# A change to a kernel

A Trainium2 kernel in raw Bass. Each change is traced through the code before it is run; then its result is given, and at the end why.

## The inputs

The reference program's inputs, by name, type and shape:

~~~text
x: float32 [4, 256, 512]
ctx_4096: float32 [4, 1601, 512]
mask_BxSxS2_ff0: float32 [4, 256, 1601]
L0_xattn_wq: float32 [512, 4096]
L0_xattn_wk: float32 [512, 1024]
L0_xattn_wv: float32 [512, 1024]
L0_xattn_wo: float32 [4096, 512]
L0_ffn_gate: float32 [8, 16]
L0_ffn_kernel: float32 [512, 512]
L0_ffn_bias: float32 [512]
L0_ffn_lora_A: float32 [16, 32, 512]
L0_ffn_lora_B: float32 [16, 512, 32]
L0_ffn_lora_A_shared: float32 [32, 512]
L0_ffn_lora_B_shared: float32 [512, 32]
~~~

## The kernel

This version passes the check below. Parts that the changes do not touch are left out, as marked.

~~~python
from contextlib import ExitStack
import concourse.bass as bass
import concourse.mybir as mybir
from concourse.alu_op_type import AluOpType as ALU
F32 = mybir.dt.float32
F32R = mybir.dt.float32r
ACT = mybir.ActivationFunctionType
AX = mybir.AxisListType
P = 128
BATCH, SQ, DM = 4, 256, 512
SK = 1601
HEADS, KVH, DH = 32, 8, 128
HPG = HEADS // KVH
DC = DM // P
QT = SQ // P
NT = BATCH * QT
HW = HPG * P
SKP = SK + 1
KTILES = -(-SK // P)
KREM = SK - (KTILES - 1) * P
KCH = [(0, 402, 402), (402, 400, 400), (802, 400, 400), (1202, 400, 399)]
NCH = len(KCH)
SCH = HPG * NCH
PARTS = [(0, 0), (0, 1), (1, 0)]
RING = 3
TV, TH = -(-KTILES // 4), KTILES + 1
TG = TV + 2 * TH
LORAS, RANK = 16, 32
EPS = 1e-5
# ... lines 30 to 34 left out
    PAIRS = KVH // 2
    with ExitStack() as ctx:
        sb = lambda name, shape, dt=F32: ctx.enter_context(nc.sbuf_tensor(name, shape, dt))
        ps = lambda name: ctx.enter_context(nc.psum_tensor(name, [P, 512], F32))
        ident = sb("q_ident", [P, P])
        xt = sb("q_x", [P, NT, DM])
        xn = sb("q_norm", [P, NT, DM])
        stats = sb("q_stats", [P, NT, 6])
        mean_var = sb("q_mean_var", [P, NT, 2])
        var_eps = sb("q_var_eps", [P, NT])
        minus_half = sb("q_minus_half", [P, NT])
        rstd = sb("q_rstd", [P, NT])
        cos_t = sb("q_cos", [P, 512])
        sin_t = sb("q_sin", [P, 512])
        xT_hl = sb("q_xT_hl", [P, 2, DC, NT * P], F32R)
        w_raw = sb("q_w_raw", [P, 2, DC, HW])
        w_hl = sb("q_w_hl", [P, 2, 2, DC, HW], F32R)
# ... lines 52 to 56 left out
        x_in, tab_in = sem("q_x_in"), sem("q_tab_in")
        w_in = [sem(f"q_w_in{i}") for i in range(2)]
        ident_set, ident_done, half_set = sem("q_ident_set"), sem("q_ident_done"), sem("q_half_set")
        stat_done, aggr_done, veps_done = sem("q_stat_done"), sem("q_aggr_done"), sem("q_veps_done")
        rstd_done, xn_done = sem("q_rstd_done"), sem("q_xn_done")
        t_filled, t_hi, t_lo = sem("q_t_filled"), sem("q_t_hi"), sem("q_t_lo")
        w_hi, w_lo = sem("q_w_hi"), sem("q_w_lo")
# ... lines 64 to 68 left out
        block = ctx.enter_context(nc.Block())
        @block.sync
        def _(sp):
            sp.dma_start(xt[:, :, :], x.rearrange("b (t p) d -> p (b t) d", p=P)).then_inc(x_in, 16)
            sp.dma_start(cos_t[:, :], cos_q).then_inc(tab_in, 16)
            sp.dma_start(sin_t[:, :], sin_q).then_inc(tab_in, 16)
            for s in range(2):
                sp.dma_start(w_raw[:, s, :, :], wq_v[:, :, s * HW:(s + 1) * HW]).then_inc(w_in[s], 16)
            def store(group, s):
                sp.wait_ge(q_lo, (group + 1) * CH + LO_CREDIT)
                sp.dma_start(q_scratch[bass.ds(group, 1), :, :, :].rearrange("o n p w -> p (o n) w").bitcast(F32),
                             q_out[:, s, :, :, :].rearrange("p n h w -> p n (h w)").bitcast(F32)).then_inc(q_stored[s], 16)
            with sp.Fori(0, PAIRS - 1) as pair:
                for s in range(2):
                    group = pair * 2 + s
                    sp.wait_ge(w_lo, group + 1)
                    sp.dma_start(w_raw[:, s, :, :], wq_v[:, :, bass.ds((group + 2) * HW, HW)]).then_inc(w_in[s], 16)
                    store(group, s)
            for s in range(2):
                store(KVH - 2 + s, s)
            for s in range(2):
                sp.wait_ge(q_stored[s], 16 * (PAIRS + 1))
# ... lines 91 to 123 left out
        def _(act):
            for s in range(2):
                act.sem_inc(q_stored[s], 16)
            def weights_hi(group, s, turn):
                act.wait_ge(w_in[s], 16 * (turn + 1))
                act.wait_ge(q_filled, (group - 1) * CH + FILLED_CREDIT)
                act.activation(w_hl[:, s, 0, :, :], w_raw[:, s, :, :], ACT.Copy).then_inc(w_hi, 1)
            def queries_hi(pair, s, last=False):
                group = pair * 2 + s
                act.wait_ge(q_stored[s], 16 * (pair + 1))
                for c in range(CH):
                    hh, tc = divmod(c, 2)
                    if c == CH // 2 and not last:
                        weights_hi(group + 1, 1 - s, pair + s)
                    act.wait_ge(q_sum, group * CH + c + 1)
                    act.activation(q_out[:, s, tc * 4:tc * 4 + 4, 0, hh * P:(hh + 1) * P],
                                   rot[:, c % 2, :].rearrange("p (n q) -> p n q", q=P), ACT.Copy).then_inc(q_hi, 1)
            weights_hi(0, 0, 0)
            for n in range(NT):
                act.wait_ge(t_filled, n + 1)
                act.activation(xT_hl[:, 0, :, n * P:(n + 1) * P],
                               t_bank[n % 2][:, :].rearrange("p (c q) -> p c q", q=P), ACT.Copy).then_inc(t_hi, 1)
            with act.Fori(0, PAIRS - 1) as pair:
                for s in range(2):
                    queries_hi(pair, s)
            queries_hi(PAIRS - 1, 0)
            queries_hi(PAIRS - 1, 1, last=True)
# ... lines 151 to 185 left out
        def _(pe):
            pe.sem_inc(q_filled, FILLED_CREDIT)
            pe.wait_ge(ident_done, 1)
            for n in range(NT):
                pe.wait_ge(xn_done, n + 1)
                if n >= 2:
                    pe.wait_ge(t_lo, n - 1)
                for c in range(DC):
                    last = pe.transpose(t_bank[n % 2][:, c * P:(c + 1) * P], xn[:, n, c * P:(c + 1) * P], ident[:, :])
                last.then_inc(t_filled, 1)
            pe.wait_ge(t_lo, NT)
            with pe.Fori(0, PAIRS) as pair:
                for s in range(2):
                    group = pair * 2 + s
                    pe.wait_ge(w_lo, group + 1)
                    for c in range(CH):
                        hh, tc = divmod(c, 2)
                        bank = q_bank[c % 4]
                        pe.wait_ge(q_mul, group * CH + c - 3 + MUL_CREDIT)
                        steps = [(a, b, k) for a, b in PARTS for k in range(DC)]
                        for a, b, k in steps:
                            last = pe.matmul(bank[:, :], w_hl[:, s, a, k, hh * P:(hh + 1) * P],
                                             xT_hl[:, b, k, tc * 512:(tc + 1) * 512],
                                             start=(a, b, k) == steps[0], stop=(a, b, k) == steps[-1])
                        last.then_inc(q_filled, 1)
def attention_stage(nc, sem, ctx_t, mask, wk, wv, cos_k, sin_k, q_scratch, o_scratch):
    with ExitStack() as ctx:
        sb = lambda name, shape, dt=F32: ctx.enter_context(nc.sbuf_tensor(name, shape, dt))
        ps = lambda name: ctx.enter_context(nc.psum_tensor(name, [P, 512], F32))
        ident = sb("a_ident", [P, P])
# ... lines 216 to 220 left out
        w_raw = sb("a_w_raw", [P, DC, DH])
# ... lines 222 to 244 left out
        ident_set, ident_done = sem("a_ident_set"), sem("a_ident_done")
# ... lines 246 to 250 left out
        w_in = sem("a_w_in")
        wk_hi, wk_lo, wv_hi, wv_lo = sem("a_wk_hi"), sem("a_wk_lo"), sem("a_wv_hi"), sem("a_wv_lo")
        p_filled, vT_done = sem("a_p_filled"), sem("a_vT_done")
        k_mul, k_sum, k_hi, k_lo = sem("a_k_mul"), sem("a_k_sum"), sem("a_k_hi"), sem("a_k_lo")
# ... lines 255 to 263 left out
        VOFF = [TV, 0]
# ... lines 265 to 269 left out
        EXP_PARTS = [(0, 802), (802, SK)]
# ... lines 271 to 291 left out
        block = ctx.enter_context(nc.Block())
        @block.sync
        def _(sp):
# ... lines 295 to 299 left out
            def load_w(w, g):
                sp.dma_start(w_raw[:, :, :], w.rearrange("(c p) n -> p c n", p=P)[:, :, bass.ds(g * DH, DH)]).then_inc(w_in, 16)
# ... lines 302 to 326 left out
            def head(b, g, hg, kind):
                T = t_base(hg)
# ... lines 329 to 361 left out
        def _(pool):
# ... lines 363 to 387 left out
            def head(b, g, hg, kind):
                T = t_base(hg)
# ... lines 390 to 401 left out
        def _(act):
# ... lines 403 to 411 left out
            def high(n, T, t, i):
                act.wait_ge(t_filled, T + i + 1)
                bank, j = t_bank[i % RING], i - VOFF[t]
                if j < -1:
                    act.activation(v_hl[:, 0, 4 * i:4 * i + 4, :], bank[:, :].rearrange("p (j d) -> p j d", d=DH),
                                   ACT.Copy).then_inc(t_hi, 1)
                elif j == -1:
                    act.activation(v_hl[0:KREM, 0, KTILES - 1, :], bank[0:KREM, 0:DH], ACT.Copy).then_inc(t_hi, 1)
                elif j < KTILES:
                    if j >= RING:
                        act.wait_ge(pv_done, n * KTILES + j - RING + 1)
                    rows = key_rows(j)
                    act.activation(pT_hl[0:rows, j % RING, 0, :], bank[0:rows, :], ACT.Copy).then_inc(t_hi, 1)
                else:
                    act.activation(inv_rows[:, :], bank[:, :], ACT.Copy).then_inc(t_hi, 1)
            def half(n, T, t, more, next_b, done=0):
# ... lines 428 to 460 left out
            def head(b, g, hg, kind):
                T = t_base(hg)
# ... lines 463 to 470 left out
        def _(dve):
            def read_scores(n, t, k):
                u, c = divmod(k, NCH)
                start, _, width = KCH[c]
# ... lines 475 to 482 left out
            def context(b, q):
                c, start, real = piece(q)
                dve.wait_ge(ctx_hi, b * PIECES + q + 1)
                dve.tensor_tensor(out=ctxT_hl[:, 1, c, start:start + real], in0=ctx_raw[:, q % 2, 0:real],
                                  in1=ctxT_hl[:, 0, c, start:start + real].bitcast(F32), op=ALU.subtract).then_inc(ctx_lo, 1)
            def low(T, t, i):
                dve.wait_ge(t_hi, T + i + 1)
                bank, j = t_bank[i % RING], i - VOFF[t]
                if j < -1:
                    high, dst = v_hl[:, 0, 4 * i:4 * i + 4, :], v_hl[:, 1, 4 * i:4 * i + 4, :]
                    src = bank[:, :].rearrange("p (j d) -> p j d", d=DH)
                elif j == -1:
                    high, dst = (v_hl[0:KREM, h, KTILES - 1, :] for h in range(2))
                    src = bank[0:KREM, 0:DH]
                else:
                    high, dst = (pT_hl[0:key_rows(j), j % RING, h, :] for h in range(2))
                    src = bank[0:key_rows(j), :]
                dve.tensor_tensor(out=dst, in0=src, in1=high.bitcast(F32), op=ALU.subtract).then_inc(t_lo, 1)
            def half(n, T, t, more, hg, b, next_b, done=0):
                for i in range(done, 2):
                    low(T, t, i)
                if more:
                    dve.wait_ge(mask_in[1 - t], 16 * ((next_b if t == 1 and next_b is not None else b) + 1))
                for i in range(STEPS[t]):
# ... lines 507 to 511 left out
                    if t == 0 and next_b is not None and i < PIECES:
                        context(next_b, i)
                    if i == SUM_AT:
                        dve.wait_ge(exp_done, (n + 1) * HPG * 2)
                        dve.tensor_tensor(out=row_sum[:, :], in0=part_sum[:, t, :, 0], in1=part_sum[:, t, :, 1],
                                          op=ALU.add).then_inc(sum_done, 1)
# ... lines 518 to 524 left out
            def keys(hg, T=None):
                for c, (start, width, _) in enumerate(KCH):
                    i = hg * NCH + c
                    if c == NCH - 1 and T is not None:
                        low(T, 1, 0)
                        low(T, 1, 1)
                    bank, r = p_bank[c % 2], c % 2
                    dve.wait_ge(p_filled, hg * 2 * NCH + c + 1)
                    if T is not None or c >= 2:
                        dve.wait_ge(k_lo, i - 1)
                    cols = slice(start, start + width)
                    dve.tensor_tensor(out=rot[0:64, r, 0:width], in0=bank[64:128, 0:width], in1=sin_t[64:128, cols], op=ALU.mult)
                    dve.tensor_tensor(out=rot[64:128, r, 0:width], in0=bank[0:64, 0:width], in1=sin_t[0:64, cols], op=ALU.mult)
                    dve.tensor_tensor(out=straight[:, r, 0:width], in0=bank[:, 0:width], in1=cos_t[:, cols], op=ALU.mult).then_inc(k_mul, 1)
                    dve.wait_ge(k_mul, i + 1)
                    dve.tensor_tensor(out=rot[:, r, 0:width], in0=rot[:, r, 0:width], in1=straight[:, r, 0:width],
                                      op=ALU.add).then_inc(k_sum, 1)
            def prologue():
                dve.sem_inc(s_read, READ_CREDIT)
                dve.sem_inc(t_lo, TURN_CREDIT)
# ... lines 545 to 551 left out
            def head(b, g, hg, kind):
                T = t_base(hg)
                next_b = b + 1 if kind == "next batch" else None
                half(hg * 2, T, 0, True, hg, b, next_b)
                if kind != "end":
                    keys(hg + 1, T + TV + TH)
                half(hg * 2 + 1, T + TV + TH, 1, kind != "end", hg, b, next_b, done=2 if kind != "end" else 0)
            over_heads(dve, prologue, head)
        @block.tensor
        def _(pe):
            def project(w_hl, bank, start, width):
                steps = [(a, b, k) for a, b in PARTS for k in range(DC)]
                for a, b, k in steps:
                    last = pe.matmul(bank[:, 0:width], w_hl[:, a, k, :], ctxT_hl[:, b, k, start:start + width],
                                     start=(a, b, k) == steps[0], stop=(a, b, k) == steps[-1])
                last.then_inc(p_filled, 1)
            def keys(hg, b, T=None):
                pe.wait_ge(wk_lo, hg + 1)
                pe.wait_ge(ctx_lo, (b + 1) * PIECES)
                for c, (start, width, _) in enumerate(KCH):
                    if c == NCH - 1 and T is not None:
# ... lines 573 to 577 left out
            def values(hg):
                pe.wait_ge(wv_lo, hg + 1)
                for c, (start, width, _) in enumerate(KCH):
# ... lines 581 to 585 left out
            def scores(n, t, k):
                u, c = divmod(k, NCH)
                start, width, _ = KCH[c]
                pe.wait_ge(s_read, n * SCH + k - 1 + READ_CREDIT)
                for i, (a, b) in enumerate(PARTS):
                    last = pe.matmul(s_bank[k % 2][:, 0:width], qT_hl[:, t, a, u * P:(u + 1) * P],
                                     kT_hl[:, b, start:start + width], start=i == 0, stop=i == 2)
                last.then_inc(s_filled, 1)
            def fill(n, T, t, i, hg):
                pe.wait_ge(t_lo, T + max(0, i - RING + 1))
                bank, j = t_bank[i % RING], i - VOFF[t]
                if j < 0:
                    tiles = range(4 * i, min(4 * i + 4, KTILES))
                    pe.wait_ge(vT_done, hg * NCH + sum(start < (tiles[-1] + 1) * P for start, _, _ in KCH))
                    for v in tiles:
                        rows = key_rows(v)
                        last = pe.transpose(bank[0:rows, (v % 4) * P:(v % 4 + 1) * P], vT[:, v * P:v * P + rows], ident[:, :])
                elif j < KTILES:
                    if j == 0:
                        pe.wait_ge(exp_done, (n + 1) * HPG * 2)
                    rows = key_rows(j)
                    for u in range(HPG):
                        last = pe.transpose(bank[0:rows, u * P:(u + 1) * P], probs[:, t, u, j * P:j * P + rows], ident[:, :])
                else:
                    pe.wait_ge(wide_done, n + 1)
                    for u in range(HPG):
                        last = pe.transpose(bank[:, u * P:(u + 1) * P], inv_wide[:, u, :], ident[:, :])
                last.then_inc(t_filled, 1)
            def half(n, T, t, more, hg, done=0):
                for i in range(done, 2):
                    fill(n, T, t, i, hg)
                for i in range(STEPS[t]):
                    if i + 2 <= STEPS[t]:
                        fill(n, T, t, i + 2, hg)
                    if more:
                        for k in chunks_at[t][i]:
                            if k == 0:
                                pe.wait_ge(q_in[1 - t], 16 * (hg + 1 + t))
                            if t == 1 and k < NCH:
                                pe.wait_ge(k_lo, (hg + 1) * NCH + k + 1)
                            scores(n + 1, 1 - t, k)
                    j = i - VOFF[t]
                    if j >= 0:
                        rows = key_rows(j)
                        pe.wait_ge(t_lo, T + i + 1)
                        for p, (a, b) in enumerate(PARTS):
                            last = pe.matmul(o_bank[:, :], v_hl[0:rows, a, j, :], pT_hl[0:rows, j % RING, b, :],
                                             start=j == 0 and p == 0, stop=j == KTILES - 1 and p == 2)
                        last.then_inc(pv_done, 1)
            def prologue():
                pe.sem_inc(t_filled, TURN_CREDIT)
                pe.wait_ge(ident_done, 1)
                pe.wait_ge(pad_set, 1)
                keys(0, 0)
                pe.wait_ge(q_in[0], 16)
                pe.wait_ge(k_lo, NCH)
                for k in range(SCH):
                    scores(0, 0, k)
            def head(b, g, hg, kind):
                T = t_base(hg)
                values(hg)
                half(hg * 2, T, 0, True, hg)
                if kind != "end":
# ... lines 649 to 656 stand in the diff
        w_hl = sb("p_w_hl", [P, 2, 2, HPG, DM], F32R)
# ... lines 658 to 795 stand in the diff
        def _(pool):
            pool.memset(ident[:, :], 0.0).then_inc(ident_set, 1)
            pool.memset(minus_half[:, :], -0.5).then_inc(half_set, 1)
# ... lines 799 to 846 stand in the diff
                dve.tensor_copy(diag[rows, :], ident[rows, rows]).then_inc(diag_done, 1)
            dve.wait_ge(diag_done, APK)
            dve.wait_ge(gates_in, 16 * APK)
# ... lines 850 to 931 stand in the diff
        sem = lambda name: ctx.enter_context(nc.semaphore(name))
        q_scratch = nc.dram_tensor("q_scratch", (KVH, NT, P, 2 * HW), F32R, kind="Internal").ap()
# ... lines 934 to 942 stand in the diff
    angle = np.arange(SKP, dtype=f)[None, :] * inv_freq[:, None]
    cos, sin = np.cos(angle.astype(np.float64)), np.sin(angle.astype(np.float64))
    cos, sin = np.concatenate([cos, cos]), np.concatenate([sin, -sin])
    scale = 1.0 / np.sqrt(float(DH))
    q = lambda a: np.tile(a[:, :SQ] * scale, (1, 512 // SQ)).astype(f)
    return q(cos), q(sin), cos.astype(f), sin.astype(f)
_INS = ["x", "ctx_4096", "mask_BxSxS2_ff0", "L0_xattn_wq", "L0_xattn_wk", "L0_xattn_wv", "L0_xattn_wo",
        "L0_ffn_gate", "L0_ffn_kernel", "L0_ffn_bias", "L0_ffn_lora_A", "L0_ffn_lora_B",
        "L0_ffn_lora_A_shared", "L0_ffn_lora_B_shared"]
_TABLES = ["cos_q", "sin_q", "cos_k", "sin_k"]
def kernel(**inputs):
    import numpy as np
    import concourse.bacc as bacc
    from concourse.bass_utils import run_bass_kernel_spmd
    nc = bacc.Bacc("TRN2", target_bir_lowering=False, num_devices=1)
# ... lines 958 to 960 left out
    for name, a in named:
        arrays[f"in_{name}"] = a
        args.append(nc.dram_tensor(f"in_{name}", a.shape, mybir.dt.from_np(a.dtype), kind="ExternalInput").ap())
    args.append(nc.dram_tensor("out", (BATCH, SQ, DM), F32, kind="ExternalOutput").ap())
    program(nc, *args)
    r = run_bass_kernel_spmd(nc, [arrays], core_ids=[0])
    return r.results[0]["out"]
~~~

## The check

Each version is built for the chip and then run in the instruction-level simulator with its race detector on. The run must end, and the outputs must be finite and agree with the reference within bounds. A version can fail by a data race, a semaphore race, a deadlock, NaN or inf, wrong values, a read of memory that it has not written, or a refusal by the build. The simulator fills memory that was never written with NaN and refuses most reads of bytes that still belong to an earlier tile.

## Change 1, to the kernel above

~~~diff
--- before.py
+++ after.py
@@ -649,8 +649,12 @@
                     keys(hg + 1, b + 1 if kind == "next batch" else b, T + TV + TH)
                 half(hg * 2 + 1, T + TV + TH, 1, kind != "end", hg, done=2 if kind != "end" else 0)
             over_heads(pe, prologue, head)
-def projection_stage(nc, sem, x, wo, o_scratch, x2):
-    PAIRS = KVH // 2
+def output_stage(nc, sem, x, wo, kern, bias, gate_t, lora_a, lora_b_t, a_shared_t, b_shared_t, o_scratch, out):
+    NK = LORAS * RANK // P
+    APK = P // RANK
+    ORDER = [4, 5, 6, 7, 0, 1, 2, 3]
+    HALF = NT // 2
+    LAST = KVH - 1
     with ExitStack() as ctx:
         sb = lambda name, shape, dt=F32: ctx.enter_context(nc.sbuf_tensor(name, shape, dt))
         w_raw = sb("p_w_raw", [P, 2, HPG, DM])
@@ -658,138 +662,87 @@
         o_raw = sb("p_o_raw", [P, 2, NT, HW])
         o_hl = sb("p_o_hl", [P, 2, 2, NT, HW], F32R)
         xt = sb("p_x", [P, NT, DM])
+        ident = sb("p_ident", [P, P])
+        diag = sb("p_diag", [P, RANK])
+        bias_rows = sb("p_bias", [P, DM])
+        gates = sb("p_gates", [P, NK, NT])
+        G = sb("p_G", [P, NK, NT, RANK])
+        asT_raw = sb("p_asT_raw", [P, DC, RANK])
+        bsT_raw = sb("p_bsT_raw", [RANK, DM])
+        asT_hl = sb("p_asT_hl", [P, 2, DC, RANK], F32R)
+        bsT_hl = sb("p_bsT_hl", [RANK, 2, DM], F32R)
+        aT_hl = sb("p_aT_hl", [P, 2, DC, NT * RANK], F32R)
+        bT_hl = sb("p_bT_hl", [P, 2, 2, DM], F32R)
+        stats = sb("p_stats", [P, NT, 6])
+        mean_var = sb("p_mean_var", [P, NT, 2])
+        var_eps = sb("p_var_eps", [P, NT])
+        minus_half = sb("p_minus_half", [P, 1])
+        rstd = sb("p_rstd", [P, NT])
+        a_raw = o_raw[:, 1, 0:HALF, :]
+        bT_raw = o_raw[:, 1, HALF:NT, :]
+        xn = o_raw[:, 0, :, :]
+        y = o_raw[:, 1, :, :]
+        xT_hl = o_hl[:, 0, :, :, :]
+        k_hl = w_hl[:, 0, :, :, :]
+        ax_hl = w_hl[:, 1, :, 0:2, :]
+        axs_hl = w_hl[0:RANK, 1, :, 2:4, :]
         acc = [ctx.enter_context(nc.psum_tensor(f"p_acc{n}", [P, DM], F32)) for n in range(NT)]
-        x_in = sem("p_x_in")
+        x_in, bias_in, gates_in, lora_in = sem("p_x_in"), sem("p_bias_in"), sem("p_gates_in"), sem("p_lora_in")
         w_in = [sem(f"p_w_in{s}") for s in range(2)]
         o_in = [sem(f"p_o_in{s}") for s in range(2)]
+        ident_set, ident_done, half_set, zeroed = sem("p_ident_set"), sem("p_ident_done"), sem("p_half_set"), sem("p_zeroed")
+        diag_done, G_done = sem("p_diag_done"), sem("p_G_done")
+        shared_hi, shared_lo = sem("p_shared_hi"), sem("p_shared_lo")
+        lora_filled, lora_hi, lora_lo = sem("p_lora_filled"), sem("p_lora_hi"), sem("p_lora_lo")
         w_hi, w_lo, o_hi, o_lo = sem("p_w_hi"), sem("p_w_lo"), sem("p_o_hi"), sem("p_o_lo")
-        group_done = sem("p_group_done")
-        x2_done = sem("p_x2_done")
-        GROUP_CREDIT = 2
-        wo_v = wo.rearrange("(g h p) n -> g p h n", p=P, h=HPG)
+        tile_done = sem("p_tile_done")
+        x2_done, stat_done, aggr_done, veps_done = sem("p_x2_done"), sem("p_stat_done"), sem("p_aggr_done"), sem("p_veps_done")
+        rstd_done, xn_done, xb_done = sem("p_rstd_done"), sem("p_xn_done"), sem("p_xb_done")
+        xT_filled, xT_hi, xT_lo = sem("p_xT_filled"), sem("p_xT_hi"), sem("p_xT_lo")
+        ax_filled, ax_hi, ax_lo = sem("p_ax_filled"), sem("p_ax_hi"), sem("p_ax_lo")
+        y_filled, y_done, stored = sem("p_y_filled"), sem("p_y_done"), sem("p_stored")
+        def lora_fills():
+            for i in range(2):
+                yield acc[i][:, :].rearrange("p (c m) -> p c m", c=2), [aT_hl[:, h, 2 * i:2 * i + 2, :] for h in range(2)]
+            for i in range(2):
+                yield acc[2 + i][:, :], [bT_hl[:, h, i, :] for h in range(2)]
+        def ax_fills(half):
+            for q in range(APK):
+                rows, cols = slice(q * RANK, (q + 1) * RANK), slice(q * P, (q + 1) * P)
+                yield acc[0][rows, cols], [ax_hl[rows, h, half, cols] for h in range(2)]
+            yield acc[1][0:RANK, :], [axs_hl[:, h, half, :] for h in range(2)]
+        AX_PARTS = APK + 1
+        Y_BANK = [2, 3, 4, 5, 6, 7, 0, 1]
         block = ctx.enter_context(nc.Block())
         @block.sync
         def _(sp):
-            def load(group, s):
-                sp.dma_start(w_raw[:, s, :, :], wo_v[bass.ds(group, 1), :, :, :].rearrange("o p h n -> (o p) h n")).then_inc(w_in[s], 16)
+            def load_w(src, s):
+                sp.dma_start(w_raw[:, s, :, :], src).then_inc(w_in[s], 16)
+            def load_group(group, s):
+                load_w(wo.rearrange("(g h p) n -> g p h n", p=P, h=HPG)[bass.ds(group, 1), :, :, :].rearrange("o p h n -> (o p) h n"), s)
                 sp.dma_start(o_raw[:, s, :, :], o_scratch[bass.ds(group, 1), :, :, :].rearrange("o n p w -> p (o n) w")).then_inc(o_in[s], 16)
-            for s in range(2):
-                load(s, s)
-            sp.dma_start(xt[:, :, :], x.rearrange("b (t p) d -> p (b t) d", p=P)).then_inc(x_in, 16)
-            with sp.Fori(0, PAIRS - 1) as pair:
-                for s in range(2):
-                    group = pair * 2 + s
-                    sp.wait_ge(w_lo, group + 1)
-                    sp.wait_ge(o_lo, group + 1)
-                    load(group + 2, s)
-        @block.scalar
-        def _(act):
-            with act.Fori(0, PAIRS) as pair:
-                for s in range(2):
-                    group = pair * 2 + s
-                    act.wait_ge(group_done, group - 1 + GROUP_CREDIT)
-                    act.wait_ge(w_in[s], 16 * (pair + 1))
-                    act.activation(w_hl[:, s, 0, :, :], w_raw[:, s, :, :], ACT.Copy).then_inc(w_hi, 1)
-                    act.wait_ge(o_in[s], 16 * (pair + 1))
-                    act.activation(o_hl[:, s, 0, :, :], o_raw[:, s, :, :], ACT.Copy).then_inc(o_hi, 1)
-        @block.gpsimd
-        def _(pool):
-            with pool.Fori(0, PAIRS) as pair:
-                for s in range(2):
-                    pool.wait_ge(w_hi, pair * 2 + s + 1)
-                    pool.tensor_tensor(out=w_hl[:, s, 1, :, :], in0=w_raw[:, s, :, :],
-                                       in1=w_hl[:, s, 0, :, :].bitcast(F32), op=ALU.subtract).then_inc(w_lo, 1)
-        @block.vector
-        def _(dve):
-            with dve.Fori(0, PAIRS) as pair:
-                for s in range(2):
-                    dve.wait_ge(o_hi, pair * 2 + s + 1)
-                    dve.tensor_tensor(out=o_hl[:, s, 1, :, :], in0=o_raw[:, s, :, :],
-                                      in1=o_hl[:, s, 0, :, :].bitcast(F32), op=ALU.subtract).then_inc(o_lo, 1)
-            dve.wait_ge(x_in, 16)
-            dve.wait_ge(group_done, KVH + GROUP_CREDIT)
-            for n in range(NT):
-                dve.tensor_tensor(out=x2[:, n, :], in0=acc[n][:, :], in1=xt[:, n, :], op=ALU.add).then_inc(x2_done, 1)
-            dve.wait_ge(x2_done, NT)
-        @block.tensor
-        def _(pe):
-            pe.sem_inc(group_done, GROUP_CREDIT)
-            def group(pair, s, first=False, final=False):
-                pe.wait_ge(w_lo, pair * 2 + s + 1)
-                pe.wait_ge(o_lo, pair * 2 + s + 1)
-                for hh in range(HPG):
-                    for n in range(NT):
-                        for i, (a, b) in enumerate(PARTS):
-                            last = pe.matmul(acc[n][:, :], o_hl[:, s, a, n, hh * P:(hh + 1) * P], w_hl[:, s, b, hh, :],
-                                             start=first and hh == 0 and i == 0, stop=final and hh == HPG - 1 and i == 2)
-                last.then_inc(group_done, 1)
-            group(0, 0, first=True)
-            group(0, 1)
-            with pe.Fori(1, PAIRS - 1) as pair:
-                for s in range(2):
-                    group(pair, s)
-            group(PAIRS - 1, 0)
-            group(PAIRS - 1, 1, final=True)
-def dense_stage(nc, sem, kern, bias, gate_t, lora_a, lora_b_t, a_shared_t, b_shared_t, x2, out):
-    NK = LORAS * RANK // P
-    APK = P // RANK
-    with ExitStack() as ctx:
-        sb = lambda name, shape, dt=F32: ctx.enter_context(nc.sbuf_tensor(name, shape, dt))
-        ident = sb("d_ident", [P, P])
-        diag = sb("d_diag", [P, RANK])
-        k_raw = sb("d_k_raw", [P, DC, DM])
-        k_hl = sb("d_k_hl", [P, 2, DC, DM], F32R)
-        bias_rows = sb("d_bias", [P, DM])
-        x2_bias = sb("d_x2_bias", [P, NT, DM])
-        a_raw = sb("d_a_raw", [P, NK, DM])
-        asT_raw = sb("d_asT_raw", [P, DC, RANK])
-        bsT_raw = sb("d_bsT_raw", [RANK, DM])
-        gates = sb("d_gates", [P, NK, NT])
-        G = sb("d_G", [P, NK, NT, RANK])
-        bT = sb("d_bT", [P, NK, DM])
-        asT_hl = sb("d_asT_hl", [P, 2, DC, RANK], F32R)
-        bs_hl = sb("d_bs_hl", [RANK, 2, DM], F32R)
-        aT_hl = sb("d_aT_hl", [P, 2, DC, NT * RANK], F32R)
-        b_hl = sb("d_b_hl", [P, 2, 2, DM], F32R)
-        stats = sb("d_stats", [P, NT, 6])
-        mean_var = sb("d_mean_var", [P, NT, 2])
-        var_eps = sb("d_var_eps", [P, NT])
-        minus_half = sb("d_minus_half", [P, NT])
-        rstd = sb("d_rstd", [P, NT])
-        xn = sb("d_norm", [P, NT, DM])
-        xT_hl = sb("d_xT_hl", [P, 2, DC, NT * P], F32R)
-        ax_hl = sb("d_ax_hl", [P, 2, NT, P], F32R)
-        axs_hl = sb("d_axs_hl", [RANK, 2, NT * P], F32R)
-        y = sb("d_y", [P, NT, DM])
-        bank = [ctx.enter_context(nc.psum_tensor(f"d_b{i}", [P, DM], F32)) for i in range(4)]
-        y_bank = [ctx.enter_context(nc.psum_tensor(f"d_y{i}", [P, DM], F32)) for i in range(4)]
-        lora_in, gates_in = sem("d_lora_in"), sem("d_gates_in")
-        k_in, bias_in = sem("d_k_in"), sem("d_bias_in")
-        ident_set, ident_done, half_set, zeroed = sem("d_ident_set"), sem("d_ident_done"), sem("d_half_set"), sem("d_zeroed")
-        diag_done, G_done = sem("d_diag_done"), sem("d_G_done")
-        k_hi, k_lo, xb_done = sem("d_k_hi"), sem("d_k_lo"), sem("d_xb_done")
-        stat_done, aggr_done, veps_done = sem("d_stat_done"), sem("d_aggr_done"), sem("d_veps_done")
-        rstd_done, xn_done = sem("d_rstd_done"), sem("d_xn_done")
-        shared_hi, shared_lo = sem("d_shared_hi"), sem("d_shared_lo")
-        filled, hi, lo = sem("d_filled"), sem("d_hi"), sem("d_lo")
-        y_filled, y_done, stored = sem("d_y_filled"), sem("d_y_done"), sem("d_stored")
-        F_AT, F_B, F_XT, F_AX, F_AXS = 0, 2, 4, 12, 14
-        block = ctx.enter_context(nc.Block())
-        @block.sync
-        def _(sp):
             for n in range(APK):
                 sp.dma_start(gates[n * RANK:(n + 1) * RANK, :, :],
                              gate_t.rearrange("(k n) b -> n k b", n=APK)[n:n + 1, :, :].to_broadcast([RANK, NK, NT])
                              ).then_inc(gates_in, 16)
-            sp.dma_start(bT[:, :, :], lora_b_t.rearrange("n r o -> (n r) o").rearrange("(k p) o -> p k o", p=P)).then_inc(lora_in, 16)
-            sp.dma_start(a_raw[:, :, :], lora_a.rearrange("n r i -> (n r) i").rearrange("(k p) i -> p k i", p=P)).then_inc(lora_in, 16)
+            sp.dma_start(a_raw, lora_a.rearrange("n r i -> (n r) i").rearrange("(k p) i -> p k i", p=P)).then_inc(lora_in, 16)
+            sp.dma_start(bT_raw, lora_b_t.rearrange("n r o -> (n r) o").rearrange("(k p) o -> p k o", p=P)).then_inc(lora_in, 16)
+            load_group(0, 0)
             sp.dma_start(asT_raw[:, :, :], a_shared_t.rearrange("(c p) r -> p c r", p=P)).then_inc(lora_in, 16)
             sp.dma_start(bsT_raw[:, :], b_shared_t).then_inc(lora_in, 16)
-            sp.dma_start(k_raw[:, :, :], kern.rearrange("(c p) n -> p c n", p=P)).then_inc(k_in, 16)
+            sp.wait_ge(lora_filled, 4)
+            load_group(1, 1)
+            sp.dma_start(xt[:, :, :], x.rearrange("b (t p) d -> p (b t) d", p=P)).then_inc(x_in, 16)
             sp.dma_start(bias_rows[:, :], bias.rearrange("(o n) -> o n", o=1).to_broadcast([P, DM])).then_inc(bias_in, 16)
+            with sp.Fori(0, KVH // 2 - 1) as pair:
+                for s in range(2):
+                    sp.wait_ge(o_lo, pair * 4 + s * 2 + 2)
+                    load_group(pair * 2 + s + 2, s)
+            sp.wait_ge(w_lo, LAST)
+            load_w(kern.rearrange("(c p) n -> p c n", p=P), 0)
             out_v = out.rearrange("b (t p) d -> (b t) p d", p=P)
-            for n in range(NT):
-                sp.wait_ge(y_done, n + 1)
+            for i, n in enumerate(ORDER):
+                sp.wait_ge(y_done, i + 1)
                 sp.dma_start(out_v[n, :, :], y[:, n, :]).then_inc(stored, 16)
             sp.wait_ge(stored, 16 * NT)
         @block.gpsimd
@@ -799,48 +752,70 @@
             pool.wait_ge(ident_set, 1)
             pool.affine_select(out=ident[:, :], in_=ident[:, :], compare_op=ALU.not_equal, fill=1.0,
                                base=0, pattern=[[-1, P]], channel_multiplier=1).then_inc(ident_done, 1)
-            pool.memset(ax_hl[:, :, :, :].bitcast(F32), 0.0).then_inc(zeroed, 1)
             pool.wait_ge(half_set, 1)
-            pool.wait_ge(veps_done, 1)
-            pool.tensor_tensor(out=rstd[:, :], in0=var_eps[:, :], in1=minus_half[:, :], op=ALU.pow).then_inc(rstd_done, 1)
-            pool.wait_ge(k_hi, 1)
-            pool.tensor_tensor(out=k_hl[:, 1, :, :], in0=k_raw[:, :, :], in1=k_hl[:, 0, :, :].bitcast(F32), op=ALU.subtract).then_inc(k_lo, 1)
             pool.wait_ge(bias_in, 16)
-            for n in range(NT):
-                pool.tensor_tensor(out=x2_bias[:, n, :], in0=x2[:, n, :], in1=bias_rows[:, :], op=ALU.add).then_inc(xb_done, 1)
-        def drains():
-            for i in range(2):
-                yield F_AT + i, bank[(F_AT + i) % 4][:, :].rearrange("p (c m) -> p c m", c=2), [aT_hl[:, h, 2 * i:2 * i + 2, :] for h in range(2)]
-            for i in range(2):
-                yield F_B + i, bank[(F_B + i) % 4][:, :], [b_hl[:, h, i, :] for h in range(2)]
-            for n in range(NT):
-                yield F_XT + n, bank[(F_XT + n) % 4][:, :].rearrange("p (c q) -> p c q", q=P), [xT_hl[:, h, :, n * P:(n + 1) * P] for h in range(2)]
-            for i in range(2):
-                for q in range(APK):
-                    rows = slice(q * RANK, (q + 1) * RANK)
-                    yield F_AX + i, bank[(F_AX + i) % 4][rows, q * P:(q + 1) * P], [ax_hl[rows, h, 4 * i + q, :] for h in range(2)]
-            for i in range(2):
-                yield F_AXS + i, bank[(F_AXS + i) % 4][0:RANK, :], [axs_hl[:, h, 512 * i:512 * (i + 1)] for h in range(2)]
+            def add_bias(i):
+                pool.wait_ge(xn_done, i + 1)
+                n = ORDER[i]
+                pool.tensor_tensor(out=xt[:, n, :], in0=xt[:, n, :], in1=bias_rows[:, :], op=ALU.add).then_inc(xb_done, 1)
+            for i, n in enumerate(ORDER):
+                pool.wait_ge(veps_done, i + 1)
+                pool.tensor_tensor(out=rstd[:, n:n + 1], in0=var_eps[:, n:n + 1], in1=minus_half[:, :], op=ALU.pow).then_inc(rstd_done, 1)
+                if i >= 2:
+                    add_bias(i - 2)
+            pool.wait_ge(tile_done, KVH * NT)
+            pool.memset(ax_hl.bitcast(F32), 0.0).then_inc(zeroed, 1)
+            add_bias(NT - 2)
+            add_bias(NT - 1)
         @block.scalar
         def _(act):
-            act.wait_ge(k_in, 16)
-            act.activation(k_hl[:, 0, :, :], k_raw[:, :, :], ACT.Copy).then_inc(k_hi, 1)
+            def high(src, dst, done):
+                act.activation(dst, src, ACT.Copy).then_inc(done, 1)
+            def weights(group, s, turn, free=None):
+                if free is not None:
+                    act.wait_ge(tile_done, free)
+                act.wait_ge(w_in[s], 16 * (turn + 1))
+                high(w_raw[:, s, :, :], w_hl[:, s, 0, :, :], w_hi)
+            def heads(s, turn):
+                act.wait_ge(o_in[s], 16 * (turn + 1))
+                for tiles in (slice(HALF, NT), slice(0, HALF)):
+                    high(o_raw[:, s, tiles, :], o_hl[:, s, 0, tiles, :], o_hi)
+            weights(0, 0, 0)
+            heads(0, 0)
+            for i, (src, (dst, _)) in enumerate(lora_fills()):
+                act.wait_ge(lora_filled, i + 1)
+                high(src, dst, lora_hi)
             act.wait_ge(lora_in, 16 * 4)
-            act.activation(asT_hl[:, 0, :, :], asT_raw[:, :, :], ACT.Copy).then_inc(shared_hi, 1)
-            act.activation(bs_hl[:, 0, :], bsT_raw[:, :], ACT.Copy).then_inc(shared_hi, 1)
-            act.wait_ge(zeroed, 1)
-            for f, src, (high, _) in drains():
-                act.wait_ge(filled, f + 1)
-                act.activation(high, src, ACT.Copy).then_inc(hi, 1)
+            high(asT_raw[:, :, :], asT_hl[:, 0, :, :], shared_hi)
+            high(bsT_raw[:, :], bsT_hl[:, 0, :], shared_hi)
+            weights(1, 1, 0)
+            heads(1, 0)
+            with act.Fori(1, KVH // 2) as pair:
+                for s in range(2):
+                    weights(pair * 2 + s, s, pair, (pair * 2 + s - 1) * NT)
+                    heads(s, pair)
+            weights(KVH, 0, KVH // 2, LAST * NT)
+            for i, n in enumerate(ORDER):
+                act.wait_ge(xT_filled, i + 1)
+                high(acc[n][:, :], xT_hl[:, 0, n, :], xT_hi)
+                if i == HALF + 1:
+                    act.wait_ge(zeroed, 1)
+                    for p, (src, (dst, _)) in enumerate(ax_fills(1)):
+                        act.wait_ge(ax_filled, 1 + p // APK)
+                        high(src, dst, ax_hi)
+            for p, (src, (dst, _)) in enumerate(ax_fills(0)):
+                act.wait_ge(ax_filled, 3 + p // APK)
+                high(src, dst, ax_hi)
         @block.vector
         def _(dve):
-            for n in range(NT):
-                dve.bn_stats(stats[:, n, :], x2[:, n, :]).then_inc(stat_done, 1)
-            for n in range(NT):
-                dve.wait_ge(stat_done, n + 1)
-                dve.bn_aggr(mean_var[:, n, :], stats[:, n, :]).then_inc(aggr_done, 1)
-            dve.wait_ge(aggr_done, NT)
-            dve.tensor_scalar(var_eps[:, :], mean_var[:, :, 1], EPS, None, ALU.add).then_inc(veps_done, 1)
+            def low(raw, parts, done):
+                dve.tensor_tensor(out=parts[1], in0=raw, in1=parts[0].bitcast(F32), op=ALU.subtract).then_inc(done, 1)
+            def group(g, s):
+                dve.wait_ge(w_hi, g + 1)
+                low(w_raw[:, s, :, :], [w_hl[:, s, h, :, :] for h in range(2)], w_lo)
+                for i, tiles in enumerate((slice(HALF, NT), slice(0, HALF))):
+                    dve.wait_ge(o_hi, 2 * g + i + 1)
+                    low(o_raw[:, s, tiles, :], [o_hl[:, s, h, tiles, :] for h in range(2)], o_lo)
             dve.wait_ge(ident_done, 1)
             for n in range(APK):
                 rows = slice(n * RANK, (n + 1) * RANK)
@@ -850,82 +825,146 @@
             dve.tensor_tensor(out=G[:, :, :, :].rearrange("p k b r -> p (k b) r"),
                               in0=gates[:, :, :].rearrange("p k b -> p (k b)").unsqueeze(2).to_broadcast([P, NK * NT, RANK]),
                               in1=diag[:, :].unsqueeze(1).to_broadcast([P, NK * NT, RANK]), op=ALU.mult).then_inc(G_done, 1)
+            group(0, 0)
+            for i, (src, parts) in enumerate(lora_fills()):
+                dve.wait_ge(lora_hi, i + 1)
+                low(src, parts, lora_lo)
             dve.wait_ge(shared_hi, 2)
-            dve.tensor_tensor(out=asT_hl[:, 1, :, :], in0=asT_raw[:, :, :], in1=asT_hl[:, 0, :, :].bitcast(F32), op=ALU.subtract).then_inc(shared_lo, 1)
-            dve.tensor_tensor(out=bs_hl[:, 1, :], in0=bsT_raw[:, :], in1=bs_hl[:, 0, :].bitcast(F32), op=ALU.subtract).then_inc(shared_lo, 1)
-            dve.wait_ge(rstd_done, 1)
-            for n in range(NT):
-                dve.tensor_scalar(xn[:, n, :], x2[:, n, :], mean_var[:, n, 0:1], rstd[:, n:n + 1],
+            low(asT_raw[:, :, :], [asT_hl[:, h, :, :] for h in range(2)], shared_lo)
+            low(bsT_raw[:, :], [bsT_hl[:, h, :] for h in range(2)], shared_lo)
+            group(1, 1)
+            with dve.Fori(1, KVH // 2) as pair:
+                for s in range(2):
+                    group(pair * 2 + s, s)
+            def norm_start(i):
+                n = ORDER[i]
+                dve.wait_ge(tile_done, LAST * NT + i + 1)
+                dve.tensor_tensor(out=xt[:, n, :], in0=acc[n][:, :], in1=xt[:, n, :], op=ALU.add).then_inc(x2_done, 1)
+                dve.wait_ge(x2_done, i + 1)
+                dve.bn_stats(stats[:, n, :], xt[:, n, :]).then_inc(stat_done, 1)
+                dve.wait_ge(stat_done, i + 1)
+                dve.bn_aggr(mean_var[:, n, :], stats[:, n, :]).then_inc(aggr_done, 1)
+                dve.wait_ge(aggr_done, i + 1)
+                dve.tensor_scalar(var_eps[:, n:n + 1], mean_var[:, n, 1:2], EPS, None, ALU.add).then_inc(veps_done, 1)
+            def norm_end(i):
+                n = ORDER[i]
+                dve.wait_ge(rstd_done, i + 1)
+                dve.tensor_scalar(xn[:, n, :], xt[:, n, :], mean_var[:, n, 0:1], rstd[:, n:n + 1],
                                   ALU.subtract, ALU.mult).then_inc(xn_done, 1)
-            for i, (f, src, (high, low)) in enumerate(drains()):
-                dve.wait_ge(hi, i + 1)
-                ins = dve.tensor_tensor(out=low, in0=src, in1=high.bitcast(F32), op=ALU.subtract)
-                if f not in (F_AX, F_AX + 1) or (i - F_AX) % APK == APK - 1:
-                    ins.then_inc(lo, 1)
-            for n in range(NT):
-                dve.wait_ge(y_filled, n + 1)
-                dve.wait_ge(xb_done, n + 1)
-                dve.tensor_tensor(out=y[:, n, :], in0=y_bank[n % 4][:, :], in1=x2_bias[:, n, :], op=ALU.add).then_inc(y_done, 1)
+            def turned_low(i):
+                n = ORDER[i]
+                dve.wait_ge(xT_hi, i + 1)
+                low(acc[n][:, :], [xT_hl[:, h, n, :] for h in range(2)], xT_lo)
+            def ax_low(half, first):
+                for p, (src, parts) in enumerate(ax_fills(half)):
+                    dve.wait_ge(ax_hi, first + p + 1)
+                    low(src, parts, ax_lo)
+            dve.wait_ge(x_in, 16)
+            for i in range(NT + 3):
+                if i < NT:
+                    norm_start(i)
+                if 1 <= i < NT + 1:
+                    norm_end(i - 1)
+                if i == NT:
+                    dve.wait_ge(w_hi, KVH + 1)
+                    low(w_raw[:, 0, :, :], [k_hl[:, h, :, :] for h in range(2)], w_lo)
+                if i >= 3:
+                    turned_low(i - 3)
+                    if i - 3 == HALF + 1:
+                        ax_low(1, 0)
+            ax_low(0, AX_PARTS)
+            for i, n in enumerate(ORDER):
+                dve.wait_ge(y_filled, i + 1)
+                dve.wait_ge(xb_done, i + 1)
+                dve.tensor_tensor(out=y[:, n, :], in0=acc[Y_BANK[i]][:, :], in1=xt[:, n, :], op=ALU.add).then_inc(y_done, 1)
         @block.tensor
         def _(pe):
-            def free(f):
-                if f >= 4:
-                    pe.wait_ge(lo, f - 3)
             def three(dst, stationary, moving, start=True, stop=True):
                 for i, (a, b) in enumerate(PARTS):
                     last = pe.matmul(dst, stationary(a), moving(b), start=start and i == 0, stop=stop and i == 2)
                 return last
-            pe.wait_ge(ident_done, 1)
-            pe.wait_ge(lora_in, 16 * 4)
+            def tile(g, s, i, first=False, final=False):
+                n = ORDER[i]
+                if i == 0:
+                    pe.wait_ge(w_lo, g + 1)
+                if i % HALF == 0:
+                    pe.wait_ge(o_lo, 2 * g + 1 + i // HALF)
+                if first and i == HALF:
+                    pe.wait_ge(lora_lo, 4)
+                for hh in range(HPG):
+                    last = three(acc[n][:, :], lambda h: o_hl[:, s, h, n, hh * P:(hh + 1) * P],
+                                 lambda h: w_hl[:, s, h, hh, :], start=first and hh == 0, stop=final and hh == HPG - 1)
+                last.then_inc(tile_done, 1)
+            def turn(i):
+                n = ORDER[i]
+                pe.wait_ge(xn_done, i + 1)
+                for c in range(DC):
+                    last = pe.transpose(acc[n][:, c * P:(c + 1) * P], xn[:, n, c * P:(c + 1) * P], ident[:, :])
+                last.then_inc(xT_filled, 1)
+            def ax(half, turned, drained):
+                pe.wait_ge(xT_lo, turned)
+                if drained:
+                    pe.wait_ge(ax_lo, drained)
+                tiles = slice(half * HALF, (half + 1) * HALF)
+                for c in range(DC):
+                    last = three(acc[0][:, :], lambda h: aT_hl[:, h, c, half * P:(half + 1) * P],
+                                 lambda h: xT_hl[:, h, tiles, c * P:(c + 1) * P], start=c == 0, stop=c == DC - 1)
+                last.then_inc(ax_filled, 1)
+                for c in range(DC):
+                    last = three(acc[1][0:RANK, :], lambda h: asT_hl[:, h, c, :],
+                                 lambda h: xT_hl[:, h, tiles, c * P:(c + 1) * P], start=c == 0, stop=c == DC - 1)
+                last.then_inc(ax_filled, 1)
+            def results(i):
+                n, bank = ORDER[i], acc[Y_BANK[i]]
+                if i == 0:
+                    pe.wait_ge(w_lo, KVH + 1)
+                pe.wait_ge(xT_lo, NT)
+                if Y_BANK[i] < 2:
+                    pe.wait_ge(ax_lo, 2 * AX_PARTS)
+                for c in range(DC):
+                    three(bank[:, :], lambda h: xT_hl[:, h, n, c * P:(c + 1) * P], lambda h: k_hl[:, h, c, :],
+                          start=c == 0, stop=False)
+                half, cols = n // HALF, slice(n % HALF * P, (n % HALF + 1) * P)
+                pe.wait_ge(ax_lo, AX_PARTS * (i // HALF + 1))
+                three(bank[:, :], lambda h: ax_hl[:, h, half, cols], lambda h: bT_hl[:, h, half, :], start=False, stop=False)
+                last = three(bank[:, :], lambda h: axs_hl[:, h, half, cols], lambda h: bsT_hl[:, h, :], start=False)
+                last.then_inc(y_filled, 1)
+            pe.wait_ge(lora_in, 16 * 2)
             pe.wait_ge(G_done, 1)
             for i in range(2):
-                free(F_AT + i)
                 for cc in range(2):
                     c = 2 * i + cc
                     for k in range(NK):
-                        last = pe.matmul(bank[(F_AT + i) % 4][:, cc * 256:(cc + 1) * 256], a_raw[:, k, c * P:(c + 1) * P],
+                        last = pe.matmul(acc[i][:, cc * 256:(cc + 1) * 256], a_raw[:, k, c * P:(c + 1) * P],
                                          G[:, k, :, :].rearrange("p b r -> p (b r)"), start=k == 0, stop=k == NK - 1)
-                last.then_inc(filled, 1)
+                last.then_inc(lora_filled, 1)
             for i in range(2):
-                free(F_B + i)
                 for k in range(NK):
-                    last = pe.matmul(bank[(F_B + i) % 4][:, :], G[:, k, i * APK:(i + 1) * APK, :].rearrange("p b r -> p (b r)"),
-                                     bT[:, k, :], start=k == 0, stop=k == NK - 1)
-                last.then_inc(filled, 1)
-            for n in range(NT):
-                pe.wait_ge(xn_done, n + 1)
-                free(F_XT + n)
-                for c in range(DC):
-                    last = pe.transpose(bank[(F_XT + n) % 4][:, c * P:(c + 1) * P], xn[:, n, c * P:(c + 1) * P], ident[:, :])
-                last.then_inc(filled, 1)
-            for i in range(2):
-                pe.wait_ge(lo, F_XT + 4 * i + 4)
-                free(F_AX + i)
-                for c in range(DC):
-                    last = three(bank[(F_AX + i) % 4][:, :], lambda h: aT_hl[:, h, c, i * P:(i + 1) * P],
-                                 lambda h: xT_hl[:, h, c, 512 * i:512 * (i + 1)], start=c == 0, stop=c == DC - 1)
-                last.then_inc(filled, 1)
-            for i in range(2):
-                free(F_AXS + i)
-                for c in range(DC):
-                    last = three(bank[(F_AXS + i) % 4][0:RANK, :], lambda h: asT_hl[:, h, c, :],
-                                 lambda h: xT_hl[:, h, c, 512 * i:512 * (i + 1)], start=c == 0, stop=c == DC - 1)
-                last.then_inc(filled, 1)
-            pe.wait_ge(k_lo, 1)
+                    last = pe.matmul(acc[2 + i][:, :], G[:, k, i * APK:(i + 1) * APK, :].rearrange("p b r -> p (b r)"),
+                                     bT_raw[:, k, :], start=k == 0, stop=k == NK - 1)
+                last.then_inc(lora_filled, 1)
+            for s in range(2):
+                for i in range(NT):
+                    tile(s, s, i, first=s == 0)
+            with pe.Fori(1, KVH // 2 - 1) as pair:
+                for s in range(2):
+                    for i in range(NT):
+                        tile(pair * 2 + s, s, i)
+            for i in range(NT):
+                tile(LAST - 1, 0, i)
+            for i in range(NT):
+                tile(LAST, 1, i, final=True)
+                if i >= 2:
+                    turn(i - 2)
             pe.wait_ge(shared_lo, 2)
-            for n in range(NT):
-                if n >= 4:
-                    pe.wait_ge(y_done, n - 3)
-                if n == 0:
-                    pe.wait_ge(lo, F_AXS + 1)
-                if n == 4:
-                    pe.wait_ge(lo, F_AXS + 2)
-                tile = slice(n * P, (n + 1) * P)
-                for c in range(DC):
-                    three(y_bank[n % 4][:, :], lambda h: xT_hl[:, h, c, tile], lambda h: k_hl[:, h, c, :], start=c == 0, stop=False)
-                three(y_bank[n % 4][:, :], lambda h: ax_hl[:, h, n, :], lambda h: b_hl[:, h, n // 4, :], start=False, stop=False)
-                last = three(y_bank[n % 4][:, :], lambda h: axs_hl[:, h, tile], lambda h: bs_hl[:, h, :], start=False)
-                last.then_inc(y_filled, 1)
+            ax(1, HALF + 2, 0)
+            turn(NT - 2)
+            turn(NT - 1)
+            for i in range(HALF - 2):
+                results(i)
+            ax(0, NT, AX_PARTS)
+            for i in range(HALF - 2, NT):
+                results(i)
 def program(nc, x, ctx_t, mask, wq, wk, wv, wo, gate_t, kern, bias, lora_a, lora_b_t, a_shared_t, b_shared_t,
             cos_q, sin_q, cos_k, sin_k, out):
     with ExitStack() as ctx:
@@ -934,9 +973,7 @@
         o_scratch = nc.dram_tensor("o_scratch", (KVH, NT, P, HW), F32, kind="Internal").ap()
         query_stage(nc, sem, x, wq, cos_q, sin_q, q_scratch)
         attention_stage(nc, sem, ctx_t, mask, wk, wv, cos_k, sin_k, q_scratch, o_scratch)
-        x2 = ctx.enter_context(nc.sbuf_tensor("x2", [P, NT, DM], F32))
-        projection_stage(nc, sem, x, wo, o_scratch, x2)
-        dense_stage(nc, sem, kern, bias, gate_t, lora_a, lora_b_t, a_shared_t, b_shared_t, x2, out)
+        output_stage(nc, sem, x, wo, kern, bias, gate_t, lora_a, lora_b_t, a_shared_t, b_shared_t, o_scratch, out)
 def rotary_tables(np):
     f = np.float32
     inv_freq = f(1.0) / np.power(f(10000.0), np.arange(0, DH, 2, dtype=f) / f(DH))
~~~

### Trace

1. The hunks, in order.
 - Header and allocations: `projection_stage` and `dense_stage` become `output_stage`. `x2`, `k_raw`, `a_raw`, `bT`, `xn`, `y` and `xT_hl` lose their own storage. `a_raw`/`bT_raw` now lie in `o_raw` slot 1, `xn` in `o_raw` slot 0, `y` in slot 1, `xT_hl` in `o_hl` slot 0, `k_hl` in `w_hl` slot 0, `ax_hl`/`axs_hl` in `w_hl` slot 1. Eight banks `acc[0..7]` serve everything.
 - Semaphores: `tile_done` replaces `group_done`; `lora_*`, `xT_*`, `ax_*` replace `filled/hi/lo`.
 - SP: the `a_raw` and `bT_raw` loads come before the group loads, then the kernel matrix and the stores in `ORDER`.
 - Pool: per-tile `rstd`, `add_bias` in place in `xt`, and a late memset of `ax_hl`.
 - Scalar, vector and tensor: the two old streams are merged.
 - `program`: one call, with no shared `x2`.

2. Space. `w_raw` 16 KiB, `w_hl` 32, `o_raw` 32, `o_hl` 64 and `xt` 16 give 160 KiB. `G` 4, `aT_hl` 8, `bT_hl` 8, `bsT_hl` 4, bias 2, `bsT_raw` 2, `asT_hl` 1 and the small ones add about 30.6. About 191 KiB is under the 208 KiB usable that the Trainium skill gives on its SBUF page. Eight PSUM tiles of 2 KiB fill exactly eight banks, as the old `acc` did. The stage declares 40 semaphores against 37 before, a growth of three.

3. Shapes. NK = 16*32/128 = 4, so `a_raw` = `o_raw[:, 1, 0:4, :]` is [128, 4, 512], as the DMA needs. `ax` moves `xT_hl[:, h, tiles, c*P:(c+1)*P]`, a 4 x 128 strided operand, into `acc[0][:, :]` of 512 columns: 512 elements both ways. The operand's rank differs from the output's; the Trainium skill does not say whether a builder minds, and the element counts agree.

4. The adapter loads. SP issues, with no wait between them:
 - `sp.dma_start(a_raw, ...).then_inc(lora_in, 16)`
 - `sp.dma_start(bT_raw, ...).then_inc(lora_in, 16)`
 - `load_group(0, 0)`, on `w_in[0]` and `o_in[0]`
 - `sp.dma_start(asT_raw[:, :, :], ...).then_inc(lora_in, 16)`
 - `sp.dma_start(bsT_raw[:, :], ...).then_inc(lora_in, 16)`

 The first `sp.wait_ge` of the stage, `sp.wait_ge(lora_filled, 4)`, comes after all of these. So four DMAs that increment `lora_in` can be in flight together, for a total of 64.

5. The waits on it. Scalar has `act.wait_ge(lora_in, 16 * 4)`, the full total, which only all four can meet. The tensor engine has `pe.wait_ge(lora_in, 16 * 2)`, where the old stage had `16 * 4`. It then reads `a_raw[:, k, c * P:(c + 1) * P]` and `bT_raw[:, k, :]`.
 Question: can 32 be reached without both of the first two loads? The Trainium skill's DMA page says completion is not FIFO per issuing engine, and that a wait on a semaphore shared by in-flight DMAs can pass on the increments of a later one.
 `asT_raw` is 512 bytes a partition and `bsT_raw` covers 32 partitions, against 8 KiB a partition for each of the first two. Partial increments of several loads can give 32 with `bT_raw` still landing.

6. Does anything else order these? `pe.wait_ge(G_done, 1)` follows `gates_in`, `diag_done` and `ident_done`, none of which depends on `bT_raw`. `load_group(0, 0)` stands between the loads on the queue, but it orders only issue. Hence the threshold 32 can be met by different sets of increments, and the matmuls on `bT_raw` or `a_raw` are not ordered after their loads. Those bytes of `o_raw` may also be unwritten when read.
 Other printed DMA waits are of another kind: `gates_in` waits for `16 * APK`, all four; `w_in` and `o_in` are per slot; `stored` waits for all eight. This partial wait stands alone.

7. Reuse of `o_raw` slot 1. `sp.wait_ge(lora_filled, 4)` comes before `load_group(1, 1)`, so PE has finished with both adapters. Closed.

8. Group loop. SP refills slot s after `o_lo >= pair*4 + s*2 + 2`: for pair 0, s 0 that is 2, both halves of group 0. For pair 2, s 1 it is 12, group 5. DVE takes `w_lo` before `o_lo` in one FIFO queue. Scalar's `free` for group 2 is 8 tiles (group 0), for group 7 it is 48 (groups 0 to 5). `heads` follows that wait, so `o_hl` is free too.

9. Banks at the start. Adapters fill `acc[0..3]`; group 0 begins with tiles 4 to 7 in `acc[4..7]`, and `if first and i == HALF` waits `lora_lo` 4 before bank 0 is reused. Closed.

10. Kernel matrix. `sp.wait_ge(w_lo, LAST)` is 7, so group 6 has left `w_raw` slot 0. `w_in[0]` has four group loads, and `weights(KVH, 0, 4, 56)` waits 80, the fifth. Tile count 56 frees `w_hl` slot 0. DVE's `w_hi` 9 and PE's `w_lo` 9 match.

11. Tail, looking for a cycle. PE `turn(0)` comes after tile 2; it needs `xn_done` 1, which DVE gives after `norm_start(1)`, needing tile 1. DVE iteration 8 does `norm_end(7)`, the kernel low part, `turned_low(5)`, then `ax_low(1, 0)`. PE `ax(1, 6, 0)` needs `xT_lo` 6, given just before `ax_low`. `zeroed` needs `tile_done` 64, which PE reaches before `ax`. `turn(6)` and `turn(7)` need `xn_done` 7 and 8, both earlier on DVE. No cycle.

12. Bank reuse in the tail. `ax(1)` writes banks 0 and 1 after turned tiles 0 and 1 (i = 4, 5) are drained. `ax(0)` waits `ax_lo` 5, and results in banks 0 and 1 wait 10. Scalar and DVE on `acc[0]` work in different 32-partition quadrants. `ax_hl` is zeroed before scalar writes it, and `axs_hl` is written behind the same `zeroed` wait. `add_bias` waits `xn_done`, after the last DVE read of `xt` before the sum. These close.

13. Weighing. Space, slot reuse, counts and the tail hold. The one fault is `pe.wait_ge(lora_in, 16 * 2)`: four unordered increments of one semaphore, with a threshold for only two. It is met near the start of the output stage, and the ambiguity exists on every schedule whichever values come out. The matching data race on `bT_raw` is its consequence, so a semaphore race is the expected first report, with a plain data race as the second choice.

Verdict before the run: it fails with a semaphore race (chance of passing: 10 in 100).

### Result

The version failed with a semaphore race.

~~~text
SemaphoreRace: PE (I-7387) waits for semaphore $165 p_lora_in >= 32, which can be met by SP (I-6962) (incremented it to 16), SP (I-6963) (incremented it to 32) and also by SP (I-6966) (incremented it to 48), SP (I-6967) (incremented it to 64): on hardware the wait may pass after either.
~~~

## Trying a fix

Steps 4 to 6 found it: PE I-7387 waits p_lora_in >= 32; SP I-6962 and I-6963 are the `a_raw` and `bT_raw` loads, I-6966 and I-6967 `asT_raw` and `bsT_raw`. The latter pair needs its own semaphore, keeping the tensor engine's early start; waiting for 64 would lose it.

~~~diff
--- before.py
+++ after.py
@@ -693,5 +693,5 @@
         ident_set, ident_done, half_set, zeroed = sem("p_ident_set"), sem("p_ident_done"), sem("p_half_set"), sem("p_zeroed")
         diag_done, G_done = sem("p_diag_done"), sem("p_G_done")
-        shared_hi, shared_lo = sem("p_shared_hi"), sem("p_shared_lo")
+        shared_in, shared_hi, shared_lo = sem("p_shared_in"), sem("p_shared_hi"), sem("p_shared_lo")
         lora_filled, lora_hi, lora_lo = sem("p_lora_filled"), sem("p_lora_hi"), sem("p_lora_lo")
         w_hi, w_lo, o_hi, o_lo = sem("p_w_hi"), sem("p_w_lo"), sem("p_o_hi"), sem("p_o_lo")
@@ -729,6 +729,6 @@
             sp.dma_start(bT_raw, lora_b_t.rearrange("n r o -> (n r) o").rearrange("(k p) o -> p k o", p=P)).then_inc(lora_in, 16)
             load_group(0, 0)
-            sp.dma_start(asT_raw[:, :, :], a_shared_t.rearrange("(c p) r -> p c r", p=P)).then_inc(lora_in, 16)
-            sp.dma_start(bsT_raw[:, :], b_shared_t).then_inc(lora_in, 16)
+            sp.dma_start(asT_raw[:, :, :], a_shared_t.rearrange("(c p) r -> p c r", p=P)).then_inc(shared_in, 16)
+            sp.dma_start(bsT_raw[:, :], b_shared_t).then_inc(shared_in, 16)
             sp.wait_ge(lora_filled, 4)
             load_group(1, 1)
@@ -786,5 +786,5 @@
                 act.wait_ge(lora_filled, i + 1)
                 high(src, dst, lora_hi)
-            act.wait_ge(lora_in, 16 * 4)
+            act.wait_ge(shared_in, 16 * 2)
             high(asT_raw[:, :, :], asT_hl[:, 0, :, :], shared_hi)
             high(bsT_raw[:, :], bsT_hl[:, 0, :], shared_hi)
~~~

`lora_in` now totals 32, so the tensor engine's wait needs both `a_raw` and `bT_raw`. Scalar waits for all 32 of `shared_in` before it reads the shared matrices, and the vector engine follows through `shared_hi`. One more semaphore is used, at a position near $165 of 256, which leaves room. The slot refills and the tail recount cleanly; a second fault hidden in the heavily reused banks and slots is the main remaining risk. Chance of passing: 88 in 100.

The patched version passed the check.

The run confirms that the split semaphore passes the check; it was not run on a chip. The patch cures the fault: each wait demands the full total of its own semaphore. It gives up nothing of the change, at the price of one more semaphore, 41 in the stage. The printed code shows no other wait to mend. The three edits were tested together, so none is proven alone.

## Why change 1 failed

The rule is on the Trainium skill's DMA page: completion is not FIFO per issuing engine, and a wait on a semaphore shared by DMAs in flight can pass on a later DMA's increments. The old `dense_stage` shared the semaphore too, but its tensor engine waited for `16 * 4`, which only all four loads can meet. By that page, matmuls on a chip could read adapter bytes not yet landed (not run).

The trace in hindsight. The forecast was right. Steps 4 and 5 decided it, and step 6 added that `G_done` does not order the adapter loads. Recounts agree: 40 semaphores against 37, about 191 KiB, 80 for the fifth load on `w_in[0]`, 10 for `2 * AX_PARTS`. Step 3's doubt about operand rank is settled, since the patched version keeps those matmuls and passes. That pass also supports, in the simulator, the cycle search of step 11 and the bank reuse of step 12. The data race on `bT_raw`, which step 13 gave as a consequence and second choice, was not reported by any run.

To carry over. When a change lowers a wait on a DMA semaphore so a consumer can start after the first few loads, check every increment of that semaphore which the lowered wait does not count. Such an increment is safe if it is ordered after the wait, or after the increments that the wait counts. If it is ordered after neither, give the early loads a semaphore of their own and wait for its full total, hold the other DMAs back until the early loads have landed, or wait for the full total of the shared semaphore and give up the early start.
